# A change to a kernel

A Trainium2 kernel in raw Bass. Each change is traced through the code before it is run; then its result is given, and at the end why.

## The inputs

From the reference program:

~~~python
kernel_name = 'mk_vit_tower_d4_tok_img256_r4_57e772'
~~~

The reference program's inputs, by name, type and shape:

~~~text
x: float32 [128, 64, 64, 3]
L0_tok_input_grid: float32 [64, 64, 2]
L0_tok_P_w: float32 [5, 32]
L0_tok_P_b: float32 [32]
L0_tok_spec_wr: float32 [4, 32, 32, 16, 16]
L0_tok_spec_wi: float32 [4, 32, 32, 16, 16]
L0_tok_conv_w: float32 [4, 32, 32, 3, 3]
L0_tok_conv_b: float32 [4, 32]
L0_tok_Q1_w: float32 [32, 32]
L0_tok_Q1_b: float32 [32]
L0_tok_Q2_w: float32 [32, 1]
L0_tok_Q2_b: float32 [1]
L0_attn_Wq: float32 [64, 64]
L0_attn_bq: float32 [64]
L0_attn_Wk: float32 [64, 64]
L0_attn_bk: float32 [64]
L0_attn_Wv: float32 [64, 64]
L0_attn_bv: float32 [64]
L0_attn_Wl: float32 [64, 64]
L0_attn_bl: float32 [64]
L0_attn_gamma: float32 [64]
L0_attn_beta: float32 [64]
L0_ffn_ln1_w: float32 [64]
L0_ffn_ln2_w: float32 [64]
L0_ffn_wq: float32 [64, 64]
L0_ffn_wk: float32 [32, 64]
L0_ffn_wv: float32 [32, 64]
L0_ffn_wo: float32 [64, 64]
L0_ffn_router_w: float32 [8, 64]
L0_ffn_w1: float32 [8, 170, 64]
L0_ffn_w2: float32 [8, 64, 170]
L0_ffn_w3: float32 [8, 170, 64]
L1_attn_ln1_g: float32 [64]
L1_attn_ln1_b: float32 [64]
L1_attn_qkv_w: float32 [64, 192]
L1_attn_qkv_b: float32 [192]
L1_attn_bias_table: float32 [1023]
L1_attn_scale: float32 []
L1_attn_proj_w: float32 [64, 64]
L1_attn_proj_b: float32 [64]
L1_attn_ln2_g: float32 [64]
L1_attn_ln2_b: float32 [64]
L1_ffn_W1: float32 [64, 256]
L1_ffn_b1: float32 [256]
L1_ffn_Wg: float32 [256, 8]
L1_ffn_bg: float32 [8]
L1_ffn_Wd: float32 [8, 256, 64]
L1_ffn_bd: float32 [8, 64]
L2_attn_ln1_g: float32 [64]
L2_attn_ln1_b: float32 [64]
L2_attn_Wx: float32 [64, 256]
L2_attn_bx: float32 [256]
L2_attn_Wq: float32 [32, 4]
L2_attn_Wk: float32 [32, 4]
L2_attn_Wv: float32 [32, 32]
L2_attn_Wo: float32 [256, 64]
L2_attn_bo: float32 [64]
L2_attn_ln2_g: float32 [64]
L2_attn_ln2_b: float32 [64]
L2_attn_W1: float32 [64, 256]
L2_attn_b1: float32 [256]
L2_attn_W2: float32 [256, 64]
L2_attn_b2: float32 [64]
L2_ffn_sW1: float32 [64, 64]
L2_ffn_sb1: float32 [64]
L2_ffn_sW2: float32 [64, 128]
L2_ffn_sb2: float32 [128]
L2_ffn_sW3: float32 [128, 64]
L2_ffn_sb3: float32 [64]
L2_ffn_eW1: float32 [4, 64, 128]
L2_ffn_eb1: float32 [4, 128]
L2_ffn_eW2: float32 [4, 128, 64]
L2_ffn_eb2: float32 [4, 64]
L2_ffn_eW3: float32 [4, 64, 64]
L2_ffn_eb3: float32 [4, 64]
L2_ffn_gW: float32 [64, 4]
L2_ffn_gb: float32 [4]
L3_attn_Wq: float32 [64, 512]
L3_attn_Wk: float32 [64, 512]
L3_attn_Wv: float32 [64, 512]
L3_attn_Wo: float32 [512, 64]
L3_ffn_Wg: float32 [64, 8]
L3_ffn_bg: float32 [8]
L3_ffn_W1: float32 [8, 64, 128]
L3_ffn_b1: float32 [8, 128]
L3_ffn_W2: float32 [8, 128, 64]
L3_ffn_b2: float32 [8, 64]
~~~

## The kernel

This version passes the check below. Parts that the changes do not touch are left out, as marked.

~~~python
import numpy as np
import concourse.bass as bass
from concourse import mybir
from contextlib import ExitStack
F32 = mybir.dt.float32
ACT = mybir.ActivationFunctionType
ALU = mybir.AluOpType
AX = mybir.AxisListType
IMGS, ROWS, COLS, WID, LAYERS = 128, 64, 64, 32, 4
MX, MY = 16, 16
J = ROWS // 2
PIX = J * COLS
# ... lines 13 to 23 left out
ORDER = (0, 2, 1, 3)
# ... lines 25 to 31 left out
    for k, (px, py) in enumerate(cls):
# ... lines 33 to 54 left out
def build_tokenizer(nc, x_pairs, grid_rows, embed_w, embed_b, spec_uv, conv_w, conv_b, q1_w, q1_b, q2_w, q2_b,
                    fwd_dram, inv_dram, tw_dram, eye_dram, tok, h_dram, g_dram, m_dram):
    with ExitStack() as ctx:
        sb = lambda n, s: ctx.enter_context(nc.sbuf_tensor(n, s, F32))
        pb = lambda n: ctx.enter_context(nc.psum_tensor(n, [128, CH], F32))
        sem = lambda n: ctx.enter_context(nc.semaphore(n))
# ... lines 61 to 70 left out
        eye = sb("eye", [128, 128])
# ... lines 72 to 199 left out
        def sp_embed_loads(sp):
# ... lines 201 to 204 left out
            sp.dma_start(eye[:], eye_dram).then_inc(basis_in, 16)
# ... lines 206 to 211 left out
        def tile_loaded(eng, t):
            eng.wait_ge(tile_in[t], 32 if t == 0 else 16)
# ... lines 214 to 301 left out
        def sp_conv_weights(sp, l):
# ... lines 303 to 307 left out
            for k in range(4):
                sp.dma_start(conv_bias[32 * k:32 * k + 32, :],
                             conv_b[bass.ds(l, 1), :].rearrange("l (c o) -> (l c) o", o=1)).then_inc(conv_in, 16)
# ... lines 311 to 449 left out
        def _(sp):
# ... lines 451 to 473 left out
        def _(pool):
# ... lines 475 to 497 left out
        def pe_z(pe, u, i, kind, l, o):
            n = 2 * i + u
            before, layers = before_layers(kind, l)
            c, bank = ORDER[o], zbank[o % 2]
# ... lines 502 to 552 left out
        def pe_pair(pe, u, i, kind, l):
            n = 2 * i + u
            before, _ = before_layers(kind, l)
# ... lines 556 to 611 left out
        def pe_head(pe, u, n, o):
# ... lines 613 to 622 left out
            if o == 2 and not is_first(n):
# ... lines 624 to 626 left out
                bank = gbank[1 - u]
# ... lines 628 to 631 left out
        def pe_last(pe, kind, l):
            before, _ = before_layers(kind, l)
# ... lines 634 to 641 left out
        def _(pe):
# ... lines 643 to 722 left out
        def _(act):
            def inverse_copy(n, layers, k):
# ... lines 725 to 728 left out
                bias = {"bias": conv_bias[:]} if k == 0 else {}
                nc.scalar.activation(inv_copy[k][:], abank[0][:], ACT.Identity, **bias).then_inc(a_copied, 1)
# ... lines 731 to 738 left out
            def scaled(n, o):
# ... lines 740 to 742 left out
                _, o1, k = step
# ... lines 744 to 834 left out
        def _(dve):
# ... lines 836 to 904 left out
            def late_part(u, n, kind, l, i):
                before, _ = before_layers(kind, l)
# ... lines 907 to 1044 left out
            nc.vector.tensor_scalar(q1_bias01[:], q1_bias[:], 0.01, None, ALU.mult).then_inc(q_ready, 1)
# ... lines 1046 to 1051 left out
TOKENS, DIM, SEQ = 8192, 64, 64
U = 2
R = range(U)
T = 4
BLK = 128 * T
ITERS = TOKENS // (BLK * U)
# ... lines 1058 to 1060 left out
def block_constants():
# ... lines 1062 to 1068 left out
    emb = np.concatenate([freqs, freqs], -1).astype(np.float32)
    sign = np.where(np.arange(hd) < hd // 2, -1.0, 1.0)
    cos, sin = np.cos(emb).T, np.sin(emb).T * sign[:, None]
    rows32 = lambda a, b: np.tile(np.concatenate([a, b], 0), (4, 1))
# ... lines 1073 to 1076 left out
    c["before"] = np.tile((e[None, :] < e[:, None]).astype(np.float32).reshape(1, 64), (128, 1))
    e = np.arange(4)
    c["before4"] = np.tile((e[None, :] < e[:, None]).astype(np.float32).reshape(1, 16), (128, 1))
    own = np.zeros((8, NTILE * 128))
    for e in range(8):
        own[e, e * HID:(e + 1) * HID] = 1.0
    c["expand"] = np.zeros((40, NTILE * 128))
    c["expand"][0:8], c["expand"][32:40] = own, own
    c["diag32"] = np.tile(np.kron(np.eye(8), np.ones((4, 32))), (4, 1))
    pairs = np.zeros((40, 4, 2, 64))
# ... lines 1087 to 1093 stand in the diff
    w = {}
    col = lambda v: np.asarray(v).reshape(-1, 1)
    row = lambda v: np.broadcast_to(np.asarray(v).reshape(1, -1), (128, np.asarray(v).size))
    aug = lambda m, b: np.concatenate([np.asarray(m), np.asarray(b).reshape(1, -1)], 0)
    twice = lambda m: np.tile(np.asarray(m), (2, 1))
    def both(m):
        p, n = np.asarray(m).shape
        out = np.zeros((2 * p, 2 * n), np.float32)
        out[:p, :n], out[p:, n:] = m, m
        return out
    def by_unit(m):
        m = np.asarray(m)
        out = np.zeros((40, 128), np.float32)
# ... lines 1107 to 1203 left out
def packed(parts):
    total = sum(np.asarray(v).shape[1] for v in parts.values())
    out, at, where = np.zeros((128, total), np.float32), 0, {}
# ... lines 1207 to 1214 left out
IN_TWO = lambda names: [f'{s}{g}' for s in names for g in range(2)]
STEPS = {('l0a', 'act'): IN_TWO(['xT', 'q', 'exp', 'pT', 'oT']),
# ... lines 1217 to 1225 stand in the diff
                  'pT1', 'oT1', 'x2', 'f.sumsq', 'f.rstd', 'f.out', 'emax', 'ediff', 'esum', 'erecip', 'probs',
                  'greater', 'equal', 'tied', 'ahead', 'rank', 'chosen', 'kept', 'kept_sum', 'kept_eps',
                  'kept_recip', 'gates'] + [f'{s}{j}' for j in range(NTILE) for s in ('up', 'hid')] + ['h_x', 'h'],
 ('l0f', 'pe'): ['r.flip', 'q', 'k', 'v', 'scores', 'pT0', 'pT1', 'attended', 'wo', 'f.flip', 'logits', 'gatesT',
                 'gu0', 'share0'] + [f'{s}{j - (s == "down")}' for j in range(1, NTILE) for s in ('gu', 'share', 'down')]
                + [f'down{NTILE - 1}', 'y'],
 ('l1a', 'act'): ['x.root2', 'x.xT', 'q', 'exp', 'pT', 'oT', 'o.root'],
 ('l1a', 'dve'): [*TWICE, 'h_b', 'k', 'v', 'biased', 'max', 'diff', 'sum', 'recip', 'p', 'proj', *NORM('o'),
                  'o.g', 'h'],
 ('l1a', 'pe'): ['x.flip', 'q', 'k', 'v', 'scores', 'pT', 'attended', 'proj'],
 ('l1f', 'act'): ['x.root', 'x.xT', 'hid0', 'hid1', 'logits', 'exp', 'ye0', 'ye1', 'ye2', 'ye3', 'yT'],
 ('l1f', 'dve'): [*NORM('x'), 'emax', 'ediff', 'esum', 'erecip', 'probs', 'greater', 'equal', 'tied', 'ahead', 'rank',
                  'chosen', 'gates', 'gT', 'kept0', 'kept1', 'kept2', 'kept3', 'h'],
 ('l1f', 'pe'): ['x.flip', 'hid0', 'hid1', 'logits', 'y0', 'logitsT', 'y1', 'y2', 'gatesT', 'y3', 'share0', 'share1',
                 'sum0', 'share2', 'sum1', 'share3', 'sum2', 'sum3', 'y'],
 ('l2a', 'act'): ['x.root2', 'x.root', 'x.xT', 'hid0', 'qk', 'kexp', 'exp', 'v', 'k4', 'q4T', 'o0', 'f.root', 'f.xT', 'ff0', 'ff1', 'yT'],
 ('l2a', 'dve'): [*TWICE, 'x.rstd', 'x.out', 'hid1', 'kmax', 'kdiff', 'max', 'diff', 'ksum', 'krecip', 'kprob', 'sum',
                  'recip', 'q4', 'kv', 'o1', 'x_bo', 'fx', *NORM('f'), 'h_fx', 'h'],
 ('l2a', 'pe'): ['x.flip', 'hid0', 'hid1', 'qk', 'qT', 'v', 'kT', 'kv', 'q4T', 'o0', 'o1', 'wo', 'f.flip', 'ff0', 'ff1',
                 'ff', 'y'],
 ('l2f', 'act'): ['x.root', 'x.xT', 's1', 'e1_0', 'exp', 's2', 'e1_1', 'e1_2', 'texp', 'e1_3', 'yT'],
 ('l2f', 'dve'): [*NORM('x'), 'biased', 'emax', 'ediff', 'esum', 'erecip', 'probs', 'greater', 'equal', 'tied',
                  'ahead', 'rank', 'chosen', 'tmax', 'tdiff', 'e2_0', 'tkept', 'tsum', 'trecip', 'gates', 'gT',
# ... lines 1249 to 1262 left out
class Signals:
# ... lines 1264 to 1273 left out
    def sem(self, stage, who):
        return self.sems[stage, who]
    def count(self, stage, who, step, u, it):
        return it * self.period[stage, who] + (self.steps[stage, who].index(step) * U + u + 1)
class Engine:
    def __init__(self, signals, who, eng, stage, it, apart=False):
        self.s, self.who, self.eng, self.stage, self.it, self.apart = signals, who, eng, stage, it, apart
        self.left = len(signals.steps[stage, who]) * U if (stage, who) in signals.steps else 0
    def need(self, who, step, u):
        self.eng.wait_ge(self.s.sem(self.stage, who), self.s.count(self.stage, who, step, u, self.it))
        if self.apart:
            self.eng.nop(nofuse=True)
    def done(self, instruction, step, u):
        instruction.then_inc(self.s.sem(self.stage, self.who), self.signals(1))
    def done_both(self, instruction):
        instruction.then_inc(self.s.sem(self.stage, self.who), self.signals(U))
    def signals(self, n):
        self.left -= n
        return n if self.left else n + self.s.period[self.stage, self.who] - len(self.s.steps[self.stage, self.who]) * U
def build_blocks(nc, tok, out_dram, weights_dram, consts_dram, where_w, where_c):
    with ExitStack() as ctx:
        sb = lambda n, s: ctx.enter_context(nc.sbuf_tensor(n, s, F32))
        sem = lambda n: ctx.enter_context(nc.semaphore(n))
        wts = sb("weights", [128, weights_dram.shape[1]])
        cst = sb("constants", [128, consts_dram.shape[1]])
        def W(name):
            src, where = (wts, where_w) if name in where_w else (cst, where_c)
            p, at, n = where[name]
            return src[0:p, at:at + n]
        hl = sb("hl", [64, TOKENS])
        hx = sb("hx", [128, TOKENS // 128, 64])
        bn = sb("bn", [64, 24])
        per = lambda n, s: [sb(f"{n}{u}", s) for u in R]
        h, x, r, sq = (per(n, [128, T, 64]) for n in ("h", "x", "r", "sq"))
        Q, K = per("qt", [128, BLK]), per("kt", [128, BLK])
# ... lines 1309 to 1321 left out
        B = [[banks[u][:, b, :] for b in range(4)] for u in R]
        loaded = sem("weights_loaded")
        h_in = [[sem(f"h_loaded{g}_{u}") for u in R] for g in R]
        rest = sem("other_weights_loaded")
        out_sent = [sem(f"out_sent{u}") for u in R]
        ready = sem("constant_tiles_ready")
        bn_done = {w: sem(f"bn_{w}") for w in ("dve", "act", "pool")}
        sig = Signals(nc, ctx, STEPS)
        eye = W("eye")
        lo, hi = slice(0, 64), slice(64, 128)
# ... lines 1332 to 1335 left out
        tf = lambda ap, t=T: ap.rearrange("p (t f) -> p t f", t=t)
        V = nc.vector
# ... lines 1338 to 1343 left out
        def moments_vector(d, tag, src, first=None):
            for u in R:
                if first:
                    first(u)
                else:
                    d.eng.wait_ge(sig.sem(d.before, "dve"), sig.count(d.before, "dve", "h", u, d.it))
                for t in range(T):
                    last = V.bn_stats(stats(u)[:, t, :], src[u][:, t, :])
                d.done(last, tag + ".stats", u)
            for u in R:
                d.need("dve", tag + ".stats", u)
                d.eng.nop(nofuse=True)
                for t in range(T):
                    last = V.bn_aggr(moments(u)[:, t, :], stats(u)[:, t, :])
                d.done(last, tag + ".aggr", u)
        def centered_vector(d, tag, src, dst):
            for u in R:
                d.need("dve", tag + ".aggr", u)
                d.done(V.tensor_tensor(dst[u][:], src[u][:], bc(mean(u), 64), ALU.subtract), tag + ".centered", u)
# ... lines 1363 to 1367 left out
        def ln_vector(d, tag, src, dst, first=None, out=None):
# ... lines 1369 to 1379 left out
        def root_scalar(a, tag):
            a.need("dve", tag + ".aggr", U - 1)
            a.done_both(nc.scalar.activation(small[:, :, 0:4], var_both, ACT.Sqrt, bias=W("eps")[:, 0:1]))
        def root2_scalar(a, eps2, column):
            a.need("dve", "x.aggr", U - 1)
            a.done_both(nc.scalar.activation(small[:, :, 4:8], var_both, ACT.Sqrt, bias=W("eps")[:, column:column + 1],
                                             scale=1.0 + eps2))
        def rms_vector(d, tag, src, dst):
            for u in R:
                d.need("act", tag + ".sq", u)
                d.done(V.reduce_sum(st[u][:, 4:8], sq[u][:], axis=AX.X), tag + ".sumsq", u)
            rstd_vector(d, tag)
            for u in R:
                d.need("dve", tag + ".rstd", u)
                d.done(V.tensor_tensor(dst[u][:], src[u][:], bc(rstd(u), 64), ALU.mult), tag + ".out", u)
        def rms_root_scalar(a, tag):
            a.need("dve", tag + ".sumsq", U - 1)
            a.done_both(nc.scalar.activation(small[:, :, 0:4], small[:, :, 4:8], ACT.Sqrt, bias=W("eps")[:, 3:4],
                                             scale=1.0 / 64))
        def rms_scalar(a, tag, src, after):
            for u in R:
                a.need("dve", after, u)
                a.done(nc.scalar.activation(sq[u][:], src[u][:], ACT.Square), tag + ".sq", u)
# ... lines 1403 to 1408 stand in the diff
            for t in range(T):
                last = nc.tensor.transpose(B[0][0][:, 128 * t:128 * t + 128], xs[:, t, :, :].rearrange("p u f -> p (u f)"),
                                           eye)
            p.done_both(last)
        def stacked_scalar(a, tag, scale=None, bias=None):
# ... lines 1414 to 1417 left out
            if bias is not None:
                kw["bias"] = W(bias)
            a.done_both(nc.scalar.activation(xTs[:], B[0][0][:], ACT.Identity, **kw))
        def gates_tensor(p, bank):
            for t in range(T):
                last = nc.tensor.transpose(bank[0:40, 128 * t:128 * t + 128], gs[:, t, :], eye)
            p.done_both(last)
        def home_tensor(p, yT, bank):
            p.need("act", "yT", 1)
            for t in range(T):
                last = nc.tensor.transpose(bank[:, 128 * t:128 * t + 128], yT[:, 128 * t:128 * t + 128], eye)
            p.done_both(last)
        x2 = lambda u: A16[u][:, 0:256]
        HALVES = ((0, lo), (1, hi))
# ... lines 1432 to 1446 left out
        def mm(out, lhsT, rhs, start=True, stop=True):
            return nc.tensor.matmul(out, lhsT, rhs, start=start, stop=stop)
# ... lines 1449 to 1467 left out
        def rank_vector(d, score, n, k, before, after, to=None):
# ... lines 1469 to 1496 left out
        a_oT = Q[1]
        by_batch = lambda ap: ap.rearrange("p (b n) -> p b n", b=BATCHES)
        a_m, a_s = st[0][:, 16:24], st[0][:, 48:56]
        def attn_tensor(p, name):
# ... lines 1501 to 1508 left out
            for b in range(BATCHES):
                for u in R:
# ... lines 1511 to 1516 stand in the diff
            p.done_both(last)
# ... lines 1518 to 1525 left out
        def attn_scalar(a, name, scale, weight=1.0):
            a.need("pe", "q", 1)
            a.done_both(nc.scalar.activation(Q[0][:], B[0][1][:], ACT.Identity, bias=W(name + "_bq")))
# ... lines 1529 to 1535 left out
        def attn_vector(d, name, rel=None):
            d.need("pe", "k", 1)
            d.done_both(V.tensor_scalar(K[0][:], B[0][2][:], W(name + "_bk"), None, ALU.add))
# ... lines 1539 to 1556 left out
        def blk(it, u):
            return U * it + u
        pick = lambda a, b: (a, b)
# ... lines 1560 to 1573 left out
        token_block = lambda it, g, u: 2 * U * it + U * g + u
# ... lines 1575 to 1640 left out
        def l0a_vector(d):
            parts = lambda g, u: g_st[g][:, u, 192:216].rearrange("p (t k) -> p t k", t=T)
            pair = lambda g, u: g_st[g][:, u, 216:224].rearrange("p (t k) -> p t k", t=T)
            for g in R:
                for u in R:
                    d.eng.wait_ge(h_in[g][u], d.it * 16 + 16)
# ... lines 1647 to 1693 left out
            for g in R:
                d.need("dve", f"recip{g}", 1)
                d.done_both(V.tensor_tensor(g_eb[g], g_eb[g], bc(g_s[g], SEQ), ALU.mult))
            for g in R:
                for u in R:
                    d.done(V.tensor_tensor(hx[:, bass.ds(T * token_block(d.it, g, u), T), :], gh[g][u][:],
                                           g_xs[g][:, :, u, :], ALU.add), f"hx{g}", u)
            for g in R:
                for u in R:
# ... lines 1703 to 1728 stand in the diff
        two_banks = lambda u, b, c: banks[u][:, b:b + 2, 256 * c:256 * c + 256]
        o4 = lambda u: A16[u][:, 1024:1536]
        yT = lambda u: A16[u][64 * u:64 * u + 64, 1536:2048]
        f_e = lambda u: A16[u][:, 3072:4096].rearrange("p (g n) -> p g n", g=16)
        heads = lambda u: A16[u][:, 3072:4096].rearrange("p (t h n) -> p t h n", t=T, h=4)
        hidden = lambda u, j: H[u][:, 0, :] if j % 2 else Q[u][:]
# ... lines 1735 to 1740 stand in the diff
                for n, part in HALVES:
                    last = mm(B[u][n][:, 0:256], W("l0f_q")[part, :], x2(u)[part, :])
# ... lines 1743 to 1756 left out
            for u in R:
                p.need("act", "v", u)
                p.need("dve", "k", u)
                for b in range(BATCHES):
                    o = slice(64 * (b % 2), 64 * (b % 2) + 64)
                    for g in range(4):
                        rows = slice(32 * g, 32 * g + 32)
                        c = at(b // 2) + 64 * (b % 2)
                        last = mm(B[u][g][o, 64 * (b // 2):64 * (b // 2) + 64], Q[u][rows, c:c + 64], K[u][rows, c:c + 64])
                p.done(last, "scores", u)
# ... lines 1767 to 1772 stand in the diff
                        last = nc.tensor.transpose(B[u][k][:, 128 * m:128 * m + 128],
                                                   f_e(u)[:, 4 * t + 2 * i:4 * t + 2 * i + 2, :].rearrange("p g n -> p (g n)"),
                                                   eye)
                    p.done(last, f"pT{k}", u)
            for u in R:
                p.need("act", "pT0", u)
                p.need("dve", "pT1", u)
                for b in range(BATCHES):
                    for i in range(2):
                        for odd, part in enumerate((lo, hi)):
# ... lines 1783 to 1787 left out
            for u in R:
                p.need("act", "oT0", u)
                p.need("dve", "oT1", u)
# ... lines 1791 to 1796 stand in the diff
                for i in range(2):
                    for n, part in HALVES:
# ... lines 1799 to 1804 stand in the diff
                    last = nc.tensor.transpose(B[u][3][0:32 * u + 8, at(t):at(t) + 128],
                                               st[u][:, 160 + 8 * t - 32 * u:168 + 8 * t], eye)
                p.done(last, "gatesT", u)
            for j in range(NTILE + 1):
                if j < NTILE:
# ... lines 1810 to 1823 left out
                    for u in R:
                        p.done(mm(B[u][3][:], W("expand")[32 * u:32 * u + 8, cols], gT(u)), f"share{j}", u)
# ... lines 1826 to 1838 left out
        def l0f_scalar(a):
# ... lines 1840 to 1852 left out
            for u in R:
                a.need("pe", "attended", u)
                a.done(nc.scalar.activation(o4(u)[lo, :], B[u][2][lo, :], ACT.Identity), "oT0", u)
# ... lines 1856 to 1861 left out
            for u in R:
                a.need("pe", "gatesT", u)
                a.done(nc.scalar.activation(gT(u), B[u][3][32 * u:32 * u + 8, :], ACT.Identity), "gatesT", u)
# ... lines 1865 to 1870 left out
            for u in R:
# ... lines 1872 to 1879 stand in the diff
            scaled_vector(d, "x", "x.rstd", sq, x, rstd, "x.out")
            table = lambda name: W(name).unsqueeze(1).unsqueeze(1).broadcast_to([128, 2, 4, SEQ])
            for u in R:
                d.need("pe", "q", u)
                d.done(V.tensor_tensor(four(two(Q[u][:])), four(two_banks(u, 0, 0)), table("cossin"), ALU.mult), "q", u)
            for m, (s, wave) in enumerate((("ka", "cos"), ("kb", "sin"))):
                for u in R:
                    d.need("pe", "k", u)
                    d.done(V.tensor_tensor(four(two(H[u][:, m, :])), four(two_banks(u, 2, m)), table(wave), ALU.mult), s, u)
            for u in R:
                d.need("dve", "kb", u)
                d.done(V.tensor_tensor(K[u][:], H[u][:, 0, :], H[u][:, 1, :], ALU.add), "k", u)
            for g in range(4):
                for u in R:
                    if g == 0:
                        d.need("pe", "scores", u)
                    d.done(V.tensor_tensor(heads(u)[:, :, g, :], tf(B[u][g][:, 0:256]), bmid(W("causal"), T), ALU.add),
                           f"masked{g}", u)
            softmax_vector(d, f_e, f_e, 16, after=("dve", "masked3"))
            for u in R:
                d.need("dve", "recip", u)
                d.done(V.tensor_tensor(f_e(u), f_e(u), bc(st[u][:, 48:64], 64), ALU.mult), "p", u)
# ... lines 1902 to 1914 left out
            for u in R:
                d.need("dve", "chosen", u)
                d.done(V.tensor_tensor(st8(u, 160), st8(u, 96), st8(u, 128), ALU.mult), "kept", u)
# ... lines 1918 to 1926 left out
            for u in R:
                d.need("dve", "kept_recip", u)
                d.done(V.tensor_tensor(st8(u, 160), st8(u, 160), bc(st[u][:, 48:52], 8), ALU.mult), "gates", u)
            for j in range(NTILE):
                for u in R:
# ... lines 1932 to 1935 left out
                    d.done(V.tensor_tensor(two(hidden(u, j)), banks[u][:, 1:3, 256:512], two(silu(u, j)), ALU.mult),
                           f"up{j}", u)
                for u in R:
                    d.need("dve", f"up{j}", u)
# ... lines 1940 to 1946 stand in the diff
                d.done(V.tensor_tensor(h[u][:], h[u][:], tf(B[u][1][:, 0:256]), ALU.add), "h", u)
        def small_softmax(d, src, n, after, exp_step, at=96, who="pe", by_half=lambda ap: ap):
            m, s = slice(80, 84), slice(84, 88)
            for u in R:
                d.need(who, after, u)
# ... lines 1952 to 1964 left out
            for u in R:
                d.need("dve", "erecip", u)
                d.done(V.tensor_tensor(st8(u, at, n), st8(u, at, n), bc(st[u][:, s], n), ALU.mult), "probs", u)
        def small_exp(a, n, step, at=96):
            for u in R:
# ... lines 1970 to 1975 stand in the diff
            for t in range(T):
                last = mm(B[0][0][:, 128 * t:128 * t + 128], a_oT[:, 128 * t:128 * t + 128], W("l1a_l"))
            p.done_both(last)
        def l1a_scalar(a):
# ... lines 1980 to 1982 left out
            stacked_scalar(a, "x", scale="l1a_g", bias="l1a_b")
            attn_scalar(a, "l1a", 1.0, W("l1a_scale"))
            table_scalar(ACT.Sqrt)
            root_scalar(a, "o")
        def l1a_vector(d):
            moments_vector(d, "x", h)
            centered_vector(d, "x", h, r)
# ... lines 1990 to 1993 left out
            attn_vector(d, "l1a", rel="l1a_rel")
# ... lines 1995 to 1998 left out
            for u in R:
                d.need("dve", "o.out", u)
                d.done(V.tensor_tensor(r[u][:], r[u][:], bmid(W("l1a_g2"), T), ALU.mult), "o.g", u)
# ... lines 2002 to 2013 left out
        f_kept = lambda u, k: (Q[u][:], K[u][:], flat4(pT[u][:, 0:4, :]), flat4(pT[u][:, 4:8, :]))[k]
        def flat4(ap):
# ... lines 2016 to 2022 stand in the diff
                p.need("dve", f"kept{k}", u)
            for u in R:
                p.done(mm(bank[rows[u], :], W("fold"), kept(u, k), start=(k == 0), stop=(k == 3)), f"sum{k}", u)
        def expert_scalar(a, k, bank, bias, kept):
            for u in R:
                a.need("pe", f"y{k}", u)
                a.done(nc.scalar.activation(kept(u, k), bank(u)[:], ACT.Identity, bias=W(bias)[:, k:k + 1]), f"ye{k}", u)
        def kept_vector(d, k, kept, who, bank):
            for u in R:
                d.need("pe", f"share{k}", u)
                d.need(who, f"ye{k}", u)
# ... lines 2034 to 2039 stand in the diff
                p.need("act", "hid1", u)
# ... lines 2041 to 2055 left out
            for t in range(T):
                last = nc.tensor.transpose(B[0][0][:, 64 * t:64 * t + 64], f_lg[:, 128 * t:128 * t + 128], eye[lo, lo])
# ... lines 2058 to 2077 left out
        def l1f_scalar(a):
# ... lines 2079 to 2093 left out
        def l1f_vector(d):
# ... lines 2095 to 2097 left out
            for u in R:
                d.need("dve", "chosen", u)
                d.done(V.tensor_tensor(gs[:, :, 32 * u:32 * u + 8], st8(u, 96), st8(u, 128), ALU.mult), "gates", u)
# ... lines 2101 to 2107 left out
        a2_v = lambda u: tf(A16[u][:, 0:1024])
# ... lines 2109 to 2112 left out
        a2_q4 = lambda u: tf(A16[u][:, 1664:2176])
        a2_k4 = lambda u: tf(A16[u][:, 2176:2688])
        a2_kv = lambda u: A16[u][:, 2688:3200].rearrange("p (g n) -> p g n", g=2)
        a2_o = lambda u: pT[u][:, 0:8, :].rearrange("p (a t) n -> p a (t n)", a=2)
        def spread(u, dst, k, part):
# ... lines 2118 to 2123 stand in the diff
                p.need("act", "hid0", u)
                p.need("dve", "hid1", u)
# ... lines 2126 to 2131 left out
            for t in range(T):
                last = nc.tensor.transpose(B[1][3][:, 128 * t:128 * t + 128], a2_raw[:, 128 * t:128 * t + 128], eye)
# ... lines 2134 to 2141 left out
            for t in range(T):
                last = nc.tensor.transpose(B[0][3][:, 128 * t:128 * t + 128], a2_k[:, 128 * t:128 * t + 128], eye)
# ... lines 2144 to 2151 left out
            for u in R:
                p.need("dve", "q4", u)
                for t in range(T):
                    last = nc.tensor.transpose(B[u][1][:, 128 * t:128 * t + 128], a2_q4(u)[:, t, :], eye)
                p.done(last, "q4T", u)
            for a in range(2):
                for u in R:
# ... lines 2159 to 2161 left out
                    for g in range(2):
                        last = mm(B[u][2 + a][:, 256 * g:256 * g + 256], a2_kv(u)[:, g, 128 * a:128 * a + 128],
                                  Q[u][:, 256 * g:256 * g + 256])
                    p.done(last, f"o{a}", u)
            for u in R:
                p.need("act", "o0", u)
                p.need("dve", "o1", u)
                for t in range(T):
                    for a in range(2):
# ... lines 2171 to 2176 stand in the diff
                for u in R:
                    p.need("act", f"ff{a}", u)
# ... lines 2179 to 2183 left out
        def l2a_pool(p):
            for u in R:
                p.need("dve", "x.out", u)
                p.done(nc.gpsimd.memset(A16[u][:, 1664:2688], 0.0), "zeros", u)
        def l2a_scalar(a):
# ... lines 2189 to 2192 left out
            stacked_scalar(a, "x", scale="l2a_g", bias="l2a_b")
            for u in R:
                a.need("pe", "hid0", u)
                a.done(nc.scalar.activation(H[u][:, 0, :], B[u][1][:], ACT.Identity, bias=W("l2a_bx")[:, 0:1]), "hid0", u)
# ... lines 2197 to 2231 left out
        def l2a_vector(d):
# ... lines 2233 to 2268 left out
            for u in R:
                d.need("pool", "zeros", u)
                d.need("dve", "recip", u)
                for k in range(2):
                    for part in (lo, hi):
                        last = V.tensor_tensor(spread(u, a2_q4, k, part).rearrange("p t (h r) -> p t h r", r=4),
                                               a2_q(u)[part].rearrange("p (t h) r -> p t h r", t=T)[:, k:T:2],
                                               bc(st[u][part, 48:80].rearrange("p (t h) -> p t h", t=T)[:, k:T:2], 4),
                                               ALU.mult)
                d.done(last, "q4", u)
            for u in R:
                d.need("pe", "kv", u)
                d.done(V.tensor_tensor(a2_kv(u), tf(B[u][0][:], 2), bmid(W("diag32"), 2), ALU.mult), "kv", u)
# ... lines 2282 to 2286 left out
            for u in R:
                d.need("pe", "wo", u)
                d.need("dve", "x_bo", u)
                d.done(V.tensor_tensor(x[u][:], x[u][:], tf(B[u][0][:, 0:256]), ALU.add), "fx", u)
# ... lines 2291 to 2296 left out
                d.done(V.tensor_tensor(h[u][:], h[u][:], of(B[1][0][:], u), ALU.add), "h", u)
        e1 = lambda u, e: pT[u][:, 4 * e:4 * e + 4, :].rearrange("p t n -> p (t n)")
# ... lines 2299 to 2304 stand in the diff
                last = mm(B[1][0][:, 8 * t:8 * t + 8], xTs[:, 128 * t:128 * t + 128], W("l2f_g"))
# ... lines 2306 to 2311 left out
            for u in R:
                p.done(mm(B[u][1][:], W("l2f_s2")[rows[u], :], Q[0][rows[u], :]), "s2", u)
# ... lines 2314 to 2319 left out
            for u in R:
                p.done(mm(B[0][0][rows[u], :], W("l2f_s3"), K[u][:], start=True, stop=False), "s3", u)
# ... lines 2322 to 2336 left out
            gates_tensor(p, B[1][0])
# ... lines 2338 to 2345 stand in the diff
                    p.need("dve", f"gated{k}", u)
                if k == 0:
                    mm(B[0][0][:], W("l2f_eb3"), e_gT, start=False, stop=False)
# ... lines 2349 to 2352 left out
        def l2f_scalar(a):
# ... lines 2354 to 2358 left out
            a.done_both(nc.scalar.activation(Q[0][:], B[0][1][:], ACT.Relu, bias=W("l2f_sb1")))
            def hidden_scalar(e):
                for u in R:
                    a.need("pe", f"e1_{e}", u)
                    a.done(nc.scalar.activation(e1(u, e), B[u][2 + e % 2][:], ACT.Relu, bias=W("l2f_eb1")[:, e:e + 1]),
# ... lines 2364 to 2377 left out
        def l2f_vector(d):
# ... lines 2379 to 2406 left out
            for u in R:
                d.need("dve", "trecip", u)
                d.done(V.tensor_tensor(gs[:, :, 32 * u:32 * u + 4], st8(u, 128, 4), bc(st[u][:, 84:88], 4), ALU.mult),
                       "gates", u)
            d.need("pe", "gatesT", 1)
            d.done_both(V.tensor_copy(e_gT, B[1][0][0:40, :]))
            inner_vector(1)
            for k in range(2):
                for u in R:
                    d.need("pe", f"share{k}", u)
                    d.need("dve", f"e2_{k}", u)
                    d.done(V.tensor_tensor(H[u][:, k, :], B[u][3 - 2 * k][:], H[u][:, k, :], ALU.mult), f"gated{k}", u)
# ... lines 2419 to 2421 left out
        V8 = lambda u: tf(A16[u][:, 0:2048])
        p3 = lambda u, k: A16[u][:, 2048 + 512 * (k % 2):2560 + 512 * (k % 2)].rearrange("p (g t n) -> p g t n", g=2, t=T)
# ... lines 2424 to 2429 stand in the diff
                for u in R:
# ... lines 2431 to 2507 left out
        def l3a_vector(d):
# ... lines 2509 to 2513 left out
            def key_vector(k):
                for u in R:
                    d.need("pe", f"k{k}", u)
                    d.done(V.tensor_copy(K[u][:], B[u][1][:]), f"k{k}", u)
# ... lines 2518 to 2531 left out
        m_gT = flat4(pT[0][0:40, 0:4, :])
# ... lines 2533 to 2538 stand in the diff
                last = mm(B[1][0][:, 16 * t:16 * t + 16], xTs[:, 128 * t:128 * t + 128], W("l3f_g"))
# ... lines 2540 to 2584 left out
        def l3f_scalar(a):
# ... lines 2586 to 2589 left out
            for e in range(8):
                for u in R:
                    a.need("pe", f"hid{e}", u)
                    a.done(nc.scalar.activation(he(u, e), B[u][1 + e % 2][:], ACT.Gelu, bias=W("l3f_b1")[:, e:e + 1]),
# ... lines 2594 to 2598 left out
        def l3f_vector(d):
# ... lines 2600 to 2610 left out
                        d.done(V.tensor_scalar(m_kept(u, k), B[u][3][:], W("l3f_b2")[:, k:k + 1], None, ALU.add), f"ye{k}", u)
                kept_vector(d, k, m_kept, "act" if k < 2 else "dve", 0)
# ... lines 2613 to 2624 stand in the diff
        block = ctx.enter_context(nc.Block())
        @block.sync
        def _(sp):
            sp.dma_start(cst[:], consts_dram).then_inc(loaded, 16)
# ... lines 2629 to 2631 left out
            for g in R:
                for u in R:
                    sp.dma_start(gh[g][u][:], tiles[token_block(0, g, u)]).then_inc(h_in[g][u], 16)
            sp.dma_start(wts[:, first:], weights_dram[:, first:]).then_inc(rest, 16)
            with sp.Fori(1, ITERS // 2) as it:
                for g in R:
                    for u in R:
                        sp.wait_ge(sig.sem("l0a", "dve"), sig.count("l0a", "dve", f"hx{g}", u, it) - sig.count("l0a", "dve", f"hx{g}", u, 1) + sig.count("l0a", "dve", f"hx{g}", u, 0))
                        sp.wait_ge(ready, 1)
                        sp.dma_start(gh[g][u][:], tiles[bass.ds(token_block(it, g, u), 1)].rearrange("b p t f -> (b p) t f"))\
                            .then_inc(h_in[g][u], 16)
            with sp.Fori(0, ITERS) as it:
                for u in R:
                    sp.wait_ge(sig.sem(STAGES[-1], "dve"), sig.count(STAGES[-1], "dve", "h", u, it))
                    sp.wait_ge(ready, 1)
                    sp.dma_start(outs[bass.ds(blk(it, u), 1)].rearrange("b p t f -> (b p) t f"), h[u][:])\
                        .then_inc(out_sent[u], 16)
            for u in R:
                sp.wait_ge(out_sent[u], 16 * ITERS)
        @block.gpsimd
        def _(pool):
            pool.wait_ge(loaded, 32)
            with pool.Fori(0, ITERS // 2) as it:
                l0a_pool(Engine(sig, "pool", pool, "l0a", it))
            pool.wait_ge(bn_done["dve"], 4)
            nc.gpsimd.tensor_tensor(bn[:, 19:20], bn[:, 18:19], W("mhalf")[lo, 0:1], ALU.pow).then_inc(bn_done["pool"], 1)
            with pool.Fori(0, ITERS) as it:
                l2a_pool(Engine(sig, "pool", pool, "l2a", it, apart=True))
        @block.tensor
        def _(pe):
            pe.wait_ge(loaded, 32)
# ... lines 2663 to 2668 stand in the diff
        @block.scalar
        def _(act):
            act.wait_ge(loaded, 32)
            with act.Fori(0, ITERS // 2) as it:
                l0a_scalar(Engine(sig, "act", act, "l0a", it))
            act.wait_ge(rest, 16)
            act.wait_ge(bn_done["dve"], 2)
            for c in range(NBN):
# ... lines 2677 to 2682 stand in the diff
        @block.vector
        def _(dve):
            nc.vector.memset(gs[:], 0.0).then_inc(ready, 1)
            dve.wait_ge(loaded, 32)
            with dve.Fori(0, ITERS // 2) as it:
                l0a_vector(Engine(sig, "dve", dve, "l0a", it))
# ... lines 2689 to 2693 left out
            dve.wait_ge(sig.sem("l0a", "dve"), sig.count("l0a", "dve", "hl1", U - 1, ITERS // 2 - 1))
            step(V.reduce_sum(bn[:, 16:17], hl[:], axis=AX.X), 1)
            step(V.tensor_scalar(bn[:, 17:18], bn[:, 16:17], -1.0 / TOKENS, None, ALU.mult), 2)
            dve.wait_ge(bn_done["act"], NBN)
            step(V.reduce_sum(bn[:, 18:19], bn[:, 0:NBN], axis=AX.X), 3)
# ... lines 2699 to 2704 stand in the diff
                    d.before = STAGES[n - 1]
                    vector[stage](d)
def tokenizer_inputs(i):
# ... lines 2708 to 2713 left out
    d["spec_uv"] = np.concatenate([np.concatenate([wr, wi], 2).reshape(LAYERS, MX, 64, CH),
                                   np.concatenate([wi, wr], 2).reshape(LAYERS, MX, 64, CH)], 3)
    d["conv_w"], d["conv_b"] = g("conv_w").transpose(0, 3, 2, 4, 1), g("conv_b")
    d["q1_w"], d["q1_b"], d["q2_w"], d["q2_b"] = g("Q1_w"), g("Q1_b"), g("Q2_w"), g("Q2_b")
    d["fwd"], d["inv"], d["tw"], d["eye"] = tokenizer_constants()
# ... lines 2719 to 2741 left out
~~~

## The check

Each version is built for the chip and then run in the instruction-level simulator with its race detector on. The run must end, and the outputs must be finite and agree with the reference within bounds. A version can fail by a data race, a semaphore race, a deadlock, NaN or inf, wrong values, a read of memory that it has not written, or a refusal by the build. The simulator fills memory that was never written with NaN and refuses most reads of bytes that still belong to an earlier tile. The race detector takes semaphore waits and drains, with what follows from them, as order. Queue order serves between TensorE's matmuls and transposes, except in the row-tile case below; on another engine it does not order a compute instruction's write after an earlier compute instruction's read, whatever the distance. It also counts as data races, when nothing orders them, two engines on one PSUM bank and 32-partition quadrant, reads included; two matmuls from different row tiles of one tiling mode into one bank and quadrant; and two Pool instructions in which different Q7 cores both read or both write the same 16 partitions, the cores being counted from each operand's start partition. A wait on an engine's compute instruction covers its earlier compute instructions. Most reads of SBUF or PSUM bytes last written under another tensor's name are refused, padding included.

## Change 1, to the kernel above

~~~diff
--- before.py
+++ after.py
@@ -1087,7 +1087,9 @@
     for u in range(2):
         for e in range(8):
             pairs[32 * u + e, e // 2, e % 2] = 1.0
-    c["pairs"] = pairs.reshape(40, 512)
+    pairs = pairs.reshape(40, 512)
+    none = np.zeros((32, 512))
+    c["pairs0"], c["pairs1"] = np.concatenate([pairs[0:8], none], 0), np.concatenate([none, pairs[32:40]], 0)
     c["fold"] = np.tile(np.eye(64), (2, 1))
     return c
 def block_weights(i):
@@ -1217,9 +1219,9 @@
  ('l0a', 'dve'): IN_TWO(['x.stats', 'x.aggr', 'x.vars', 'x.centered', 'x.out', 'k', 'v', 'max', 'diff', 'sum', 'recip',
                          'p', 'hx', 'hl']),
  ('l0a', 'pe'): IN_TWO(['flip', 'q', 'k', 'v', 'scores', 'pT', 'attended', 'hl']),
- ('l0b', 'act'): ['y'],
- ('l0b', 'dve'): ['normed', 'h'],
- ('l0b', 'pe'): ['y'],
+ ('l0b', 'act'): IN_TWO(['y']),
+ ('l0b', 'dve'): IN_TWO(['normed', 'h']),
+ ('l0b', 'pe'): IN_TWO(['y']),
  ('l0f', 'act'): ['x.root2', 'x.root', 'r.xT', 'v', 'exp', 'pT0', 'oT0', 'f.sq', 'f.root', 'f.xT', 'exp_router', 'gatesT']
                  + [f'silu{j}' for j in range(NTILE)] + ['yT'],
  ('l0f', 'dve'): [*TWICE, 'x.rstd', 'x.out', 'q', 'ka', 'kb', 'k', 'masked0', 'masked1', 'masked2', 'masked3', 'max', 'diff', 'sum', 'recip', 'p',
@@ -1403,6 +1405,9 @@
         x_of = [xs[:, :, u, :] for u in R]
         rows = (lo, hi)
         of = lambda ap, u, n=64: ap.rearrange("p (t c) -> p t c", t=T)[:, :, n * u:n * u + n]
+        def fill(n, bank):
+            for _ in range(n):
+                mm(bank[:], cst[:, 0:128], cst[:, 0:512])
         def stacked_tensor(p, tag, after):
             for u in R:
                 p.need("dve", after, u)
@@ -1511,6 +1516,7 @@
                     last = mm(B[1][u][rows[u], 64 * b:64 * b + 64], Q[0][rows[u], 64 * b:64 * b + 64],
                               K[0][rows[u], 64 * b:64 * b + 64])
             p.done_both(last)
+            fill(6, B[0][1])
             p.need("dve", "p", 1)
             for t in range(T):
                 last = nc.tensor.transpose(B[1][2][:, 128 * t:128 * t + 128], a_e[:, 128 * t:128 * t + 128], eye)
@@ -1703,26 +1709,30 @@
                     d.need("pe", f"hl{g}", u)
                     d.done(V.tensor_scalar(hl[:, bass.ds(BLK * token_block(d.it, g, u), BLK)], B[g][2 + u][lo, :],
                                            W("l0a_bl"), None, ALU.add), f"hl{g}", u)
+        g_n = pick(Q, K)
         def l0b_scalar(a):
-            for u in R:
-                a.need("dve", "normed", u)
-                a.done(nc.scalar.activation(Q[u][lo, :], Q[u][lo, :], ACT.Relu, bias=W("l0a_beta")), "y", u)
+            for g in R:
+                for u in R:
+                    a.need("dve", f"normed{g}", u)
+                    a.done(nc.scalar.activation(g_n[g][u][lo, :], g_n[g][u][lo, :], ACT.Relu, bias=W("l0a_beta")), f"y{g}", u)
         def l0b_tensor(p):
-            for u in R:
-                p.need("act", "y", u)
-                for t in range(T):
-                    last = nc.tensor.transpose(B[u][0][:, 64 * t:64 * t + 64], Q[u][lo, 128 * t:128 * t + 128],
-                                               eye[lo, lo])
-                p.done(last, "y", u)
+            for g in R:
+                for u in R:
+                    p.need("act", f"y{g}", u)
+                    for t in range(T):
+                        last = nc.tensor.transpose(B[u][g][:, 64 * t:64 * t + 64], g_n[g][u][lo, 128 * t:128 * t + 128],
+                                                   eye[lo, lo])
+                    p.done(last, f"y{g}", u)
         def l0b_vector(d):
-            for u in R:
-                d.done(V.tensor_scalar(Q[u][lo, :], hl[:, bass.ds(BLK * blk(d.it, u), BLK)], bn[:, 17:18],
-                                       bn[:, 20:21], ALU.add, ALU.mult), "normed", u)
-            for u in R:
-                d.need("pe", "y", u)
-                d.eng.wait_ge(out_sent[u], d.it * 16)
-                d.done(V.tensor_tensor(h[u][:], tf(B[u][0][:, 0:256]), hx[:, bass.ds(T * blk(d.it, u), T), :],
-                                       ALU.add), "h", u)
+            for g in R:
+                for u in R:
+                    d.done(V.tensor_scalar(g_n[g][u][lo, :], hl[:, bass.ds(BLK * token_block(d.it, g, u), BLK)], bn[:, 17:18],
+                                           bn[:, 20:21], ALU.add, ALU.mult), f"normed{g}", u)
+            for g in R:
+                for u in R:
+                    home = hx[:, bass.ds(T * token_block(d.it, g, u), T), :]
+                    d.need("pe", f"y{g}", u)
+                    d.done(V.tensor_tensor(home, tf(B[u][g][:, 0:256]), home, ALU.add), f"h{g}", u)
         vv = lambda u: A16[u][:, 512:1024].rearrange("p (n m i d) -> p n m i d", n=2, m=4, i=2)
         two = lambda ap: ap.rearrange("p (n c) -> p n c", n=2)
         four = lambda ap: ap.rearrange("p n (b c) -> p n b c", c=SEQ)
@@ -1735,6 +1745,7 @@
         silu = lambda u, j: H[u][:, 1, :] if j % 2 else K[u][:]
         gT = lambda u: tmp[u][32 * u:32 * u + 8, :]
         def l0f_tensor(p):
+            fill(5, B[0][2])
             halves_tensor(p, "r", r, "r.out")
             for u in R:
                 p.need("act", "r.xT", u)
@@ -1767,6 +1778,9 @@
             for k in range(2):
                 for u in R:
                     if k == 0:
+                        if u == 0:
+                            p.need("dve", "masked0", 0)
+                            fill(12, B[0][0])
                         p.need("dve", "p", u)
                     for m in range(4):
                         t, i = 2 * k + m // 2, m % 2
@@ -1791,6 +1805,7 @@
                 for t in range(T):
                     last = mm(B[u][1][:, 64 * t:64 * t + 64], o4(u)[:, 128 * t:128 * t + 128], W("l0f_wo"))
                 p.done(last, "wo", u)
+            fill(2, B[0][2])
             halves_tensor(p, "f", r, "f.out")
             for u in R:
                 p.need("act", "f.xT", u)
@@ -1799,6 +1814,7 @@
                         last = mm(B[u][2 + n][:, 8 * i:8 * i + 8], x2(u)[part, 128 * i:128 * i + 128],
                                   W("l0f_router")[part, :])
                 p.done(last, "logits", u)
+            fill(6, B[0][0])
             for u in R:
                 p.need("dve", "gates", u)
                 for t in range(T):
@@ -1872,8 +1888,11 @@
                 a.need("pe", f"down{NTILE - 1}", u)
                 a.done(nc.scalar.activation(yT(u), B[u][0][64 * u:64 * u + 64, :], ACT.Identity), "yT", u)
         def l0f_vector(d):
-            moments_vector(d, "x", h)
-            centered_vector(d, "x", h, sq)
+            h0 = [hx[:, bass.ds(T * blk(d.it, u), T), :] for u in R]
+            def ready0(u):
+                d.eng.wait_ge(sig.sem("l0b", "dve"), sig.count("l0b", "dve", "h1", U - 1, ITERS // 2 - 1))
+            moments_vector(d, "x", h0, first=ready0)
+            centered_vector(d, "x", h0, sq)
             again_vector(d)
             scaled_vector(d, "x", "x.rstd2", sq, r, again, "r.out")
             rstd_vector(d, "x")
@@ -1940,7 +1959,8 @@
                     d.need("pe", f"share{j}", u)
                     d.done(V.tensor_tensor(hidden(u, j), B[u][3][:], hidden(u, j), ALU.mult), f"hid{j}", u)
             for u in R:
-                d.done(V.tensor_tensor(h[u][:], h[u][:], x[u][:], ALU.add), "h_x", u)
+                d.eng.wait_ge(out_sent[u], d.it * 16)
+                d.done(V.tensor_tensor(h[u][:], h0[u], x[u][:], ALU.add), "h_x", u)
             for u in R:
                 d.need("pe", "y", u)
                 d.need("dve", "h_x", u)
@@ -1970,6 +1990,7 @@
                 a.need("dve", "ediff", u)
                 a.done(nc.scalar.activation(st8(u, at, n), st8(u, at, n), ACT.Exp), step, u)
         def l1a_tensor(p):
+            fill(4, B[0][0])
             stacked_tensor(p, "x", "r.out")
             attn_tensor(p, "l1a")
             p.need("act", "oT", 1)
@@ -2016,7 +2037,7 @@
             return ap.rearrange("p t n -> p (t n)")
         def share_tensor(p, k, gT, bank):
             for u in R:
-                p.done(mm(B[u][bank][:], W("pairs")[32 * u:32 * u + 8, 128 * k:128 * k + 128], gT[32 * u:32 * u + 8, :]),
+                p.done(mm(B[u][bank][:], W(f"pairs{u}")[:, 128 * k:128 * k + 128], gT),
                        f"share{k}", u)
         def sum_tensor(p, k, kept, bank):
             for u in R:
@@ -2034,6 +2055,7 @@
                 d.done(V.tensor_tensor(kept(u, k), B[u][bank][:], kept(u, k), ALU.mult), f"kept{k}", u)
         f_bank = lambda u, k: B[u][(3, 1, 2, 3)[k]]
         def l1f_tensor(p):
+            fill(9, B[0][1])
             stacked_tensor(p, "x", "x.out")
             projected_tensor(p, "l1f_w1", "x", "hid")
             for u in R:
@@ -2118,6 +2140,7 @@
             rep = 2 * k + (0 if part is lo else 1)
             return dst(u)[part, k:T:2, 32 * rep:32 * rep + 32]
         def l2a_tensor(p):
+            fill(5, B[0][2])
             stacked_tensor(p, "x", "r.out")
             projected_tensor(p, "l2a_wx", "x", "hid")
             for u in R:
@@ -2171,6 +2194,7 @@
                         last = mm(B[u][0][:, 64 * t:64 * t + 64], a2_o(u)[:, a, 128 * t:128 * t + 128],
                                   W("l2a_wo")[:, 64 * a:64 * a + 64], start=(a == 0), stop=(a == 1))
                 p.done(last, "wo", u)
+            fill(4, B[1][2])
             stacked_tensor(p, "f", "f.out")
             projected_tensor(p, "l2a_w1", "f", "ff")
             for a in range(2):
@@ -2299,6 +2323,7 @@
         e_gT = A16[0][0:40, 0:512]
         e_yT = A16[0][:, 512:1024]
         def l2f_tensor(p):
+            fill(4, B[0][0])
             stacked_tensor(p, "x", "x.out")
             p.need("act", "x.xT", 1)
             for t in range(T):
@@ -2338,8 +2363,7 @@
             p.need("dve", "gT", 1)
             for k in range(2):
                 for u in R:
-                    last = mm(B[u][3 - 2 * k][:], W("pairs")[32 * u:32 * u + 4, 128 * k:128 * k + 128],
-                              e_gT[32 * u:32 * u + 4, :])
+                    last = mm(B[u][3 - 2 * k][:], W(f"pairs{u}")[:, 128 * k:128 * k + 128], e_gT)
                     p.done(last, f"share{k}", u)
             for k in range(2):
                 for u in R:
@@ -2424,6 +2448,7 @@
         o3 = lambda u, k: pT[u][:, 4 * k:4 * k + 4, :].rearrange("p t n -> p (t n)")
         y3 = A16[0][:, 3072:3584]
         def l3a_tensor(p):
+            fill(4, B[0][0])
             stacked_tensor(p, "x", "x.out")
             p.need("act", "x.xT", 1)
             for t in (1, 2, 3, 0):
@@ -2533,6 +2558,7 @@
         m_yT = flat4(pT[0][:, 4:8, :])
         m_kept = lambda u, k: (Q[u][:], K[u][:], H[u][:, 0, :], H[u][:, 1, :])[k]
         def l3f_tensor(p):
+            fill(4, B[0][0])
             stacked_tensor(p, "x", "x.out")
             p.need("act", "x.xT", 1)
             for t in range(T):
@@ -2613,12 +2639,12 @@
             for u in R:
                 d.need("pe", "y", u)
                 d.done(V.tensor_tensor(h[u][:], h[u][:], of(B[1][2][:], u), ALU.add), "h", u)
-        STAGES = ("l0b", "l0f", "l1a", "l1f", "l2a", "l2f", "l3a", "l3f")
-        tensor = dict(l0b=l0b_tensor, l0f=l0f_tensor, l1a=l1a_tensor, l1f=l1f_tensor, l2a=l2a_tensor, l2f=l2f_tensor,
+        STAGES = ("l0f", "l1a", "l1f", "l2a", "l2f", "l3a", "l3f")
+        tensor = dict(l0f=l0f_tensor, l1a=l1a_tensor, l1f=l1f_tensor, l2a=l2a_tensor, l2f=l2f_tensor,
                       l3a=l3a_tensor, l3f=l3f_tensor)
-        scalar = dict(l0b=l0b_scalar, l0f=l0f_scalar, l1a=l1a_scalar, l1f=l1f_scalar, l2a=l2a_scalar, l2f=l2f_scalar,
+        scalar = dict(l0f=l0f_scalar, l1a=l1a_scalar, l1f=l1f_scalar, l2a=l2a_scalar, l2f=l2f_scalar,
                       l3a=l3a_scalar, l3f=l3f_scalar)
-        vector = dict(l0b=l0b_vector, l0f=l0f_vector, l1a=l1a_vector, l1f=l1f_vector, l2a=l2a_vector, l2f=l2f_vector,
+        vector = dict(l0f=l0f_vector, l1a=l1a_vector, l1f=l1f_vector, l2a=l2a_vector, l2f=l2f_vector,
                       l3a=l3a_vector, l3f=l3f_vector)
         first = where_w["l0a_beta"][1] + where_w["l0a_beta"][2]
         NBN = 16
@@ -2663,6 +2689,8 @@
             with pe.Fori(0, ITERS // 2) as it:
                 l0a_tensor(Engine(sig, "pe", pe, "l0a", it, apart=True))
             pe.wait_ge(rest, 16)
+            with pe.Fori(0, ITERS // 2) as it:
+                l0b_tensor(Engine(sig, "pe", pe, "l0b", it, apart=True))
             with pe.Fori(0, ITERS) as it:
                 for stage in STAGES:
                     tensor[stage](Engine(sig, "pe", pe, stage, it, apart=True))
@@ -2677,6 +2705,8 @@
                 nc.scalar.activation(tmp[0][lo, :], hl[:, BLK * c:BLK * c + BLK], ACT.Square, bias=bn[:, 17:18],
                                      accum_out=bn[:, c:c + 1]).then_inc(bn_done["act"], 1)
                 act.wait_ge(bn_done["act"], c + 1)
+            with act.Fori(0, ITERS // 2) as it:
+                l0b_scalar(Engine(sig, "act", act, "l0b", it))
             with act.Fori(0, ITERS) as it:
                 for stage in STAGES:
                     scalar[stage](Engine(sig, "act", act, stage, it))
@@ -2699,6 +2729,8 @@
             step(V.tensor_scalar(bn[:, 18:19], bn[:, 18:19], 1.0 / TOKENS, 1e-5, ALU.mult, ALU.add), 4)
             dve.wait_ge(bn_done["pool"], 1)
             step(V.tensor_tensor(bn[:, 20:21], bn[:, 19:20], W("l0a_gamma"), ALU.mult), 5)
+            with dve.Fori(0, ITERS // 2) as it:
+                l0b_vector(Engine(sig, "dve", dve, "l0b", it))
             with dve.Fori(0, ITERS) as it:
                 for n, stage in enumerate(STAGES):
                     d = Engine(sig, "dve", dve, stage, it)
~~~

### Trace

1. The diff, in order.
- `pairs` becomes `pairs0` and `pairs1`, each 40×512, in the constants.
- The `l0b` steps become `y0,y1`, `normed0,normed1,h0,h1` and `y0,y1`.
- `fill(n, bank)` is new: n full matmuls from `cst` into one bank, with no semaphore.
- Fills enter `attn_tensor` (B[0][1]), `l0f` (B[0][2], B[0][0], B[0][2], B[0][0]), `l1a` (B[0][0]), `l1f` (B[0][1]), `l2a` (B[0][2], B[1][2]), and `l2f`, `l3a`, `l3f` (B[0][0]).
- `l0b` gets its own loop of `ITERS // 2` trips, in Q and K, banks B[u][0] and B[u][1], with results stored in place in `hx`.
- `l0f_vector` reads `hx` through `h0` and waits on `h1`. The `out_sent` wait moves to `h_x`.
- The shares take all 40 rows of the gate tile.
- `STAGES` loses `l0b`.

2. Shapes of the pairs. `pairs[0:8]` plus 32 zero rows gives 40×512, and 32 zero rows plus `pairs[32:40]` gives the same. Both contract 40 rows starting at partition 0 with a 40-row gate tile. Are rows 8 to 31 of that tile written? `gates_tensor` transposes `gs[:, t, :]` into `bank[0:40, ...]`, `gs` is zeroed by `nc.vector.memset(gs[:], 0.0)`, and `e_gT` is copied from `B[1][0][0:40, :]`. So those rows are finite zeros in l2f. `m_gT` is declared with 40 rows; the l1f and l3f copies are left out.

3. In l2f the old code used four gate rows per unit and the new one uses eight. Are rows 4 to 7 stale? l1f writes `gs[:, :, 32 * u:32 * u + 8]` and l2f rewrites only 0 to 3, so yes. But `pairs[32u+e, e//2, e%2] = 1` puts e = 4..7 in blocks k = 2 and 3, while l2f uses k = 0 and 1. The stale gates meet zero weights. Both units' rows are ready: `p.need("dve", "gT", 1)` follows a `done_both`.

4. l0b by hand. TOKENS 8192 and BLK 512 give ITERS = 8 and four trips. `token_block` = 4·it + 2g + u gives 0..3 on the first trip, 8..11 on trip 2 and 12..15 on the last: all 16 blocks once. Per trip DVE signals 8, Act 4 and PE 4, matching the step lists. The last `done` pads up to the period.

5. Is K free when l0b first writes it? DVE waited for `hl1` of the last l0a trip, and that follows PE's `hl`, hence PE's earlier reads and what PE waited on. K and B[u][1] are idle by then. `hx` was written before `hl1` on the same engine, and a wait covers earlier instructions.

6. Second trip of l0b. `normed0` overwrites Q after DVE met `d.need("pe", f"y{g}", u)` for every pair, so Act and PE are finished with it. PE overwrites B[u][g] after waiting for Act's `y{g}`, which waited for this trip's `normed{g}`; that DVE instruction covers the previous trip's `h{g}`, which read the bank. The in-place `home` add has one PSUM input and identical element addresses.

7. l0f's start. `ready0` waits for `3·period + 8` (`h1` has index 3, and 3·2+1+1 = 8), reached on the last l0b trip. It remains true on later trips. All of `hx` is complete, and nothing in the main loop's printed lines rewrites it.

8. With l0b removed from the main loop, do l0f's writes to the statistics and `sq` lose an ordering after l3f? On trip it ≥ 1 they follow DVE's wait on l3f's `pe y`. PE issued that after `p.need("act", "yT", 1)` in `home_tensor`; yT follows the sums and therefore DVE's `kept3`. Thus DVE's, Act's and PE's earlier reads are ordered before. The only DVE work after that wait is `h`, which touches `h` and B[1][2], neither written by `stats` or `centered`.

9. The output buffer. `h_x` now makes the trip's first write to `h`. Before it stands `out_sent[u] >= 16·it`: 0, 16, ..., 112. The previous store is therefore complete, and one store per unit is in flight. On trip 0 earlier `h` reads lie before DVE's `hl1` wait. `d.before` for l0f is now l3f, but `first` is given so that branch is not taken.

10. Fills: legality. `cst[:, 0:128]` and `cst[:, 0:512]` give 128×512 fp32, exactly one bank. `pe.wait_ge(loaded, 32)` covers the constant load, and `packed` starts from zeros. Could a large constant overflow? The product is not consumed where the following writers are visible, and those use the default `start=True` or transpose.

11. Fills inside stages: does another engine still read the bank?
- attn B[0][1]: Act read it to make Q[0], and the scores just before consume Q[0]; their wait is in left-out lines.
- l0f B[0][0] (12): `p.need("dve", "masked0", 0)` is the reader of B[0][0].
- l0f B[0][2] (2): `oT0` and `oT1` were awaited for both units before `wo`.
- l0f B[0][0] (6): `pT0` and `f.xT` were awaited, and the logits live in B[u][2] and B[u][3].
- l2a B[1][2]: `o0` and `o1` were awaited before `wo`, whose output is B[u][0].

12. Fills at stage starts, against the previous stage's `h` read.
- l0f B[0][2]: l3f's `h` reads B[1][2], and the Gelu reads of B[0][2] precede yT. On trip 0, B[0][2] was read by `hl0`, which lies before l0b's chain.
- l1a B[0][0]: l0f's `h` reads B[u][1], and yT read B[0][0] before.
- l1f B[0][1]: l1a's projection is in B[0][0], deliberately another bank.
- l2f B[0][0]: l2a's `h` reads B[1][0], and `fx` on B[0][0] precedes f.out.
- l2a, l3a: the final banks of l1f and l2f are in left-out lines, as is l3a's for l3f.

13. Row tiles. Scores in l0f use 32-row tiles in B[0][0], and the full-array fill follows a DVE wait on a later read. The other fills follow completed groups through awaited evacuations. The Trainium skill limits the hazard to different row tiles in one bank, and full-array fills form one tile.

14. The constants grow by 512 columns, 2 KiB per partition; the total cannot be formed.

15. Weighing: the riskiest new accesses are the unsynchronised stage-start fills. The printed ones close by the evacuation waits, such as `p.need("act", "yT", 1)`; three depend on unseen banks. The l0b split is closed by `h1` and the `out_sent` wait. The forecast is that the version passes.

Verdict before the run: it passes the check (chance of passing: 77 in 100).

### Result

The version passed the check. It also gave the right result on a Trainium2 chip.

## Why change 1 passed

A near version failed with a data race:

~~~text
PsumBankConflict: PSUM bank conflict (core 0): PE WRITE(banks0) and the earlier DVE READ(banks0) both use PSUM bank 1, partitions 0-31, and nothing orders them: the earlier instruction is DVE instruction #7550 and engine PE is only synchronized with DVE instructions through #7547.
Prior Instruction I-12499 : DVE TensorTensor out=[dt.float32@hx_set:R[DVE_tmp_12506][[4096, 128], [1, 256]]] in=[dt.float32@banks0_set+512:[[2048, 128], [1, 256]], dt.float32@hx_set:R[DVE_tmp_12506][[4096, 128], [1, 256]]] op=AluOpType.add  update:S[l0b_dve_done]++1
[cut]
~~~

From that version to this one:

~~~diff
--- before.py
+++ after.py
@@ -1746,5 +1746,5 @@
         gT = lambda u: tmp[u][32 * u:32 * u + 8, :]
         def l0f_tensor(p):
-            fill(5, B[0][1])
+            fill(5, B[0][2])
             halves_tensor(p, "r", r, "r.out")
             for u in R:
@@ -1960,10 +1960,10 @@
                     d.done(V.tensor_tensor(hidden(u, j), B[u][3][:], hidden(u, j), ALU.mult), f"hid{j}", u)
             for u in R:
-                d.done(V.tensor_tensor(h[u][:], h[u][:], x[u][:], ALU.add), "h_x", u)
+                d.eng.wait_ge(out_sent[u], d.it * 16)
+                d.done(V.tensor_tensor(h[u][:], h0[u], x[u][:], ALU.add), "h_x", u)
             for u in R:
                 d.need("pe", "y", u)
                 d.need("dve", "h_x", u)
-                d.eng.wait_ge(out_sent[u], d.it * 16)
-                d.done(V.tensor_tensor(h[u][:], h0[u], tf(B[u][1][:, 0:256]), ALU.add), "h", u)
+                d.done(V.tensor_tensor(h[u][:], h[u][:], tf(B[u][1][:, 0:256]), ALU.add), "h", u)
         def small_softmax(d, src, n, after, exp_step, at=96, who="pe", by_half=lambda ap: ap):
             m, s = slice(80, 84), slice(84, 88)
~~~

The weakest place is the unsynchronised fill that opens `l0f_tensor`, straight after the l0b loop. PE's last waits there are on Act's `y1`. Act waited on `normed1`, so PE is ordered behind all four `normed` writes of the last trip and none of the four `h` adds. Those adds read `tf(B[u][g][:, 0:256])`: banks 0 and 1 of each unit.

The near version had `fill(5, B[0][1])`. Its message names a PE write and a DVE add from `banks0_set+512` into `hx`: the `h1` read for u = 0. PE is ordered through #7547 and the read is #7550; three later fits `normed1` of u = 1, then `h0`, `h0`, `h1`.

`fill(5, B[0][2])` avoids both open banks. Bank 2 was last read by `hl0` in l0a, and DVE's later `normed1` covers that read. On later trips the opposing read is l3f's, `of(B[1][2][:], u)`, in unit 1's banks.

The deciding rule, stated by the check and the message and matched by the PSUM skill page, is that two engines on one bank and quadrant need an order, reads included. The page adds that a TensorE write meeting a VectorE read raises `PSUM_COLLISION`.

The trace in hindsight. The forecast was right. Step 12 decided it: for the fill at l0f's start it named `hl0` as the reader of B[0][2] on trip 0 and placed it "before l0b's chain". It did not say that B[0][1] was still being read by `h1` there, the neighbour that the near run hit.



Steps 2, 8, 11, 12 and 14 rested in part on left-out lines: the other gate copies, l3f's sums, the scores' wait, the last banks of l1f, l2f and l3f's predecessor, and the space total. The pass settles these doubts for the simulator, and the stated chip run gave the right result.

To carry over. When a matmul with no wait is added at a stage boundary, list the PSUM banks that the previous stage's last reads by other engines still use, and find which of those reads PE's latest wait actually covers.
